# A change to a kernel

A Trainium2 kernel in raw Bass. Each change is traced through the code before it is run; then its result is given, and at the end why.

## The inputs

From the reference program:

~~~python
kernel_name = 'mk_gnn_preln_d1_gnn_r64_18f078'
_drawn_inputs = setup_inputs
def setup_inputs(seed: int=0):
    np.random.seed(seed)
    _w = jnp.asarray
    def _rec_inputs():
        import jax
        import jax.numpy as jnp
        _gk = jax.random.key(seed)
        x = -0.0003713 + 1 * jax.random.normal(jax.random.fold_in(_gk, 1), (50000, 256), jnp.float32)
        src = jax.random.randint(jax.random.fold_in(_gk, 2), (12500,), 0, 50000, jnp.int32)
        dst = jnp.minimum((50000 * jax.random.uniform(jax.random.fold_in(_gk, 3), (12500,)) ** 2.0).astype(jnp.int32), 49999)
        _o = jnp.argsort(dst, stable=True)
        src = src[_o]
        dst = dst[_o]
        edge_attr_256 = 9.41057e-06 + 1 * jax.random.normal(jax.random.fold_in(_gk, 11), (12500, 256), jnp.float32)
        return (x, src, dst, edge_attr_256)
    x, src, dst, edge_attr_256 = _rec_inputs()
    def _L0_gnn_setup():
        import jax, jax.numpy as jnp
        import numpy as np
        N, E, NIN, H, C = (50000, 12500, 256, 8, 32)
        HC = H * C
        key = jax.random.key(seed)
        ks = jax.random.split(key, 12)
        s = 0.05
        x = jax.random.normal(ks[0], (N, NIN), dtype=jnp.float32)
        edge_index = jax.random.randint(ks[1], (2, E), 0, N, dtype=jnp.int64)
        edge_attr = jax.random.normal(ks[2], (E, NIN), dtype=jnp.float32)
        Wq = jax.random.normal(ks[3], (NIN, HC), dtype=jnp.float32) * s
        bq = jax.random.normal(ks[4], (HC,), dtype=jnp.float32) * s
        Wk = jax.random.normal(ks[5], (NIN, HC), dtype=jnp.float32) * s
        bk = jax.random.normal(ks[6], (HC,), dtype=jnp.float32) * s
        Wv = jax.random.normal(ks[7], (NIN, HC), dtype=jnp.float32) * s
        bv = jax.random.normal(ks[8], (HC,), dtype=jnp.float32) * s
        We = jax.random.normal(ks[9], (NIN, HC), dtype=jnp.float32) * s
        Ws = jax.random.normal(ks[10], (NIN, HC), dtype=jnp.float32) * s
        bs = jax.random.normal(ks[11], (HC,), dtype=jnp.float32) * s
        return {'x': x, 'edge_index': edge_index, 'edge_attr': edge_attr, 'Wq': Wq, 'bq': bq, 'Wk': Wk, 'bk': bk, 'Wv': Wv, 'bv': bv, 'We': We, 'Ws': Ws, 'bs': bs}
    _L0_gnn_all = _L0_gnn_setup()
    _L0_gnn_in = {k: v for k, v in _L0_gnn_all.items() if k in ('Wq', 'bq', 'Wk', 'bk', 'Wv', 'bv', 'We', 'Ws', 'bs')}
    del _L0_gnn_all
    return {'x': x, 'src': src, 'dst': dst, 'edge_attr_256': edge_attr_256, 'L0_gnn_Wq': _L0_gnn_in['Wq'], 'L0_gnn_bq': _L0_gnn_in['bq'], 'L0_gnn_Wk': _L0_gnn_in['Wk'], 'L0_gnn_bk': _L0_gnn_in['bk'], 'L0_gnn_Wv': _L0_gnn_in['Wv'], 'L0_gnn_bv': _L0_gnn_in['bv'], 'L0_gnn_We': _L0_gnn_in['We'], 'L0_gnn_Ws': _L0_gnn_in['Ws'], 'L0_gnn_bs': _L0_gnn_in['bs']}
def setup_inputs(seed=0):
    import zlib
    import numpy as np
    out = dict(_drawn_inputs(seed))
    spreads = {}
    factors = {'L0_gnn_bq': 8.0, 'L0_gnn_Wk': 3.501, 'L0_gnn_bk': 8.0, 'L0_gnn_bv': 3.217}
    for name, (base, spread) in spreads.items():
        noise = np.random.default_rng([zlib.crc32(name.encode()), seed]).standard_normal(out[name].shape)
        drawn = base * np.exp(spread * noise) if base else spread * noise
        out[name] = jnp.asarray(drawn.astype(out[name].dtype))
    for name, factor in factors.items():
        out[name] = (out[name] * factor).astype(out[name].dtype)
    return out
~~~

## The kernel

This version passes the check below.

~~~python
from contextlib import ExitStack
import concourse.bass as bass
from concourse import mybir
F32 = mybir.dt.float32
I32 = mybir.dt.int32
BF16 = mybir.dt.bfloat16
ALU = mybir.AluOpType
ACT = mybir.ActivationFunctionType
AX = mybir.AxisListType
P = 128
def build(nc, x, src, dst, edge_attr, Wq, bq, Wk, bk, Wv, bv, We, Ws, bs, out):
    N, D = x.shape
    E = src.shape[0]
    C = 32
    H = D // C
    KC = D // P
    HD = C + 1
    SCALE = float(C) ** -0.5
    EPS = 1e-5
    JT = 4
    GROUP = JT * P
    TILES = -(-E // P)
    FULL = N // GROUP
    REST = N - FULL * GROUP
    RJ = 3
    RP = REST // RJ
    assert FULL == TILES - 1 and RP * RJ == REST and RP <= P and TILES % 2 == 0
    LAST_EDGES = E - (TILES - 1) * P
    PADDED = TILES * P
    PAD_DST = 1 << 16
    SKIP = 1 << 17
    NEG = -3.0e38
    APART = 2.0 ** 110
    assert N < PAD_DST
    dst_table = nc.dram_tensor("dst_table", (PADDED + 2,), F32, kind="Internal").ap()
    src_table = nc.dram_tensor("src_table", (PADDED,), I32, kind="Internal").ap()
    edge_table = nc.dram_tensor("edge_table", (PADDED,), I32, kind="Internal").ap()
    ctx = ExitStack()
    with ctx:
        def sb(name, shape, dt=F32):
            return ctx.enter_context(nc.sbuf_tensor(name, shape, dt))
        def sem(name):
            return ctx.enter_context(nc.semaphore(name))
        def sem2(name):
            return [sem(f"{name}{u}") for u in range(2)]
        w_qs = sb("w_qs", [P, KC, 2 * D])
        w_kv = sb("w_kv", [P, KC, 2 * D])
        w_e = sb("w_e", [P, KC, D])
        ones3 = sb("ones3", [3, P], BF16)
        bias_row = sb("bias_row", [1, 2 * D])
        bias_part = [sb(f"bias_part{k}", [1, 2 * D], BF16) for k in range(3)]
        bias3 = sb("bias3", [3, 2 * D], BF16)
        bs_all = sb("bs_all", [P, D])
        bvs_all = sb("bvs_all", [P, D])
        ident = sb("ident", [P, P])
        minus_half = sb("minus_half", [P, JT + 2])
        last_row = sb("last_row", [P, 1])
        raw_dst = sb("raw_dst", [TILES, P], I32)
        raw_src = sb("raw_src", [TILES, P], I32)
        raw_edge = sb("raw_edge", [TILES, P], I32)
        ends = sb("ends", [1, 2])
        scaled_dst = sb("scaled_dst", [TILES, P])
        table_i = sb("table_i", [TILES, 2, P], I32)
        table_f = sb("table_f", [TILES, 4, P])
        dst_col = sb("dst_col", [P, TILES + 1])
        same_next = sb("same_next", [P, TILES])
        dst_next = sb("dst_next", [P, TILES])
        gather_rows = sb("gather_rows", [P, TILES, 3], I32)
        scatter_rows = sb("scatter_rows", [P, TILES], I32)
        x_in = [sb(f"x_in{u}", [P, JT, D]) for u in range(2)]
        x_bs = [sb(f"x_bs{u}", [P, JT, D]) for u in range(2)]
        y_out = [sb(f"y_out{u}", [P, JT, D]) for u in range(2)]
        normed = [sb(f"normed{u}", [P, JT, D]) for u in range(2)]
        hT = [sb(f"hT{j}", [P, 2, KC, P]) for j in range(2)]
        rows_now = [sb(f"rows_now{u}", [P, 3], I32) for u in range(2)]
        x_src = [sb(f"x_src{u}", [P, D]) for u in range(2)]
        x_dst = [sb(f"x_dst{u}", [P, D]) for u in range(2)]
        e_in = [sb(f"e_in{u}", [P, D]) for u in range(2)]
        dst_row = [sb(f"dst_row{u}", [P, P + 2]) for u in range(2)]
        edge_normed = [sb(f"edge_normed{u}", [P, 2, D]) for u in range(2)]
        bn = sb("bn", [P, JT + 2, 6])
        stats = [sb(f"stats{u}", [P, JT + 2, 2]) for u in range(2)]
        var_eps = sb("var_eps", [P, JT + 2])
        shift = [sb(f"shift{u}", [P, JT + 2]) for u in range(2)]
        rstd = [sb(f"rstd{u}", [P, JT + 2]) for u in range(2)]
        hT_edge = sb("hT_edge", [P, 2, KC, P])
        eT = sb("eT", [P, KC, P])
        e_sb = sb("e_sb", [P, D])
        q_sb = sb("q_sb", [P, D])
        k_sb = sb("k_sb", [P, D])
        qk = sb("qk", [P, D])
        v_sb = sb("v_sb", [P, D])
        alpha = sb("alpha", [P, H])
        breaks = sb("breaks", [H, P + 1])
        run_max = [sb(f"run_max{u}", [H, P]) for u in range(2)]
        seg_max = sb("seg_max", [H, P])
        rise = sb("rise", [H, 1])
        below = sb("below", [P, H])
        weighted = sb("weighted", [P, H, HD])
        same = [sb(f"same{u}", [P, P]) for u in range(2)]
        carry_to = [sb(f"carry_to{u}", [P, P]) for u in range(2)]
        fade = sb("fade", [P, H])
        sums_sb = sb("sums_sb", [P, H, HD])
        carried = sb("carried", [P, H, HD])
        recip = sb("recip", [P, H])
        attn = sb("attn", [P, D])
        final = sb("final", [P, TILES, D])
        SLOTS = 7
        scatter_now = sb("scatter_now", [P, SLOTS], I32)
        assert TILES % SLOTS == 0 and SLOTS <= 2 * JT
        def staged(slot):
            return x_bs[slot // JT][:, slot % JT, :]
        def bank(name):
            return ctx.enter_context(nc.psum_tensor(name, [P, 512], F32))
        ps_hT_edge = bank("ps_hT_edge")
        ps_hT = bank("ps_hT")
        ps_y = [bank(f"ps_y{j}") for j in range(2)]
        ps_sums_bank = bank("ps_sums")
        ps_qs = bank("ps_qs")
        ps_kv = bank("ps_kv")
        ps_e = bank("ps_e")
        ps_sums = ps_sums_bank[:, 0:H * HD]
        ps_alphaT = ps_e[0:H, 0:P]
        ps_seg_max = ps_e[:, P:P + H]
        ps_rise = ps_e[:, P + H:P + 2 * H]
        ps_eT = ps_e[:, 0:D]
        ps_ev = ps_e[:, D:2 * D]
        ps_tab = ps_qs
        s_weights = sem("weights_loaded")
        s_bias = sem("biases_loaded")
        s_bias_in = sem("bias_row_loaded")
        s_bias_cut = sem("bias_parts_ready")
        s_bias3 = sem("bias3_ready")
        s_bvs = sem("bvs_ready")
        s_const = sem("const_ready")
        s_fill = sem("padding_filled")
        s_raw = sem("raw_indices_loaded")
        s_iota = sem("edge_numbers_ready")
        s_scaled = sem("scaled_dst_ready")
        s_tables = sem("tables_written")
        s_tab_in = sem("tables_loaded")
        s_tab_f = sem("tables_float")
        s_tab_T = sem("tables_transposed")
        s_cols = sem("index_columns_ready")
        s_same_next = sem("same_next_ready")
        s_x = sem2("x_arrived")
        s_row = sem2("dst_row_arrived")
        s_gath = sem2("gathered")
        s_store = sem2("y_stored")
        s_rows_now = sem("rows_now_ready")
        s_bn = sem("bn_ready")
        s_stats = sem("stats_ready")
        s_var = sem("var_eps_ready")
        s_rstd = sem("rstd_ready")
        s_shift = sem("shift_ready")
        s_norm = sem("normed_ready")
        s_edgeT = sem("edge_rows_transposed")
        s_eT = sem("edge_attr_transposed")
        s_nodeT = sem("node_rows_transposed")
        s_hT_edge = sem("hT_edge_ready")
        s_eTs = sem("eT_ready")
        s_hT = sem("hT_ready")
        s_proj = sem("projected")
        s_mm = sem("node_products_done")
        s_xbs = sem("x_bs_ready")
        s_y = sem("y_ready")
        s_e = sem("e_ready")
        s_q = sem("q_ready")
        s_k = sem("k_ready")
        s_qk = sem("qk_ready")
        s_v = sem("v_ready")
        s_part = sem("final_part_ready")
        s_alpha = sem("alpha_ready")
        s_break = sem("breaks_ready")
        s_same = sem("same_ready")
        s_alphaT = sem("alpha_transposed")
        s_run = sem("run_max_ready")
        s_seg = sem("seg_max_ready")
        s_rise = sem("rise_ready")
        s_back = sem("seg_max_back")
        s_below = sem("below_ready")
        s_exp = sem("exp_ready")
        s_fade = sem("fade_ready")
        s_weighted = sem("weighted_ready")
        s_carried = sem("carried_ready")
        s_sums = sem("sums_done")
        s_sums_sb = sem("sums_sb_ready")
        s_recip = sem("recip_ready")
        s_attn = sem("attn_ready")
        s_final = sem("final_ready")
        s_staged = sem("staged_ready")
        s_scat = [sem(f"scattered{k}") for k in range(SLOTS)]
        s_held = sem("waits_held")
        def nodes(n_is_last):
            return (RP, RJ) if n_is_last else (P, JT)
        def wait(eng, s, value):
            if isinstance(value, int) and value <= 0:
                return
            eng.wait_ge(s, value)
        def hold(eng):
            eng.sem_inc(s_held, 1)
        def loop(body, first_peeled=1, last_peeled=1):
            pairs = TILES // 2
            for i in range(first_peeled):
                for u in range(2):
                    body(2 * i + u, i, u)
            yield first_peeled, pairs - last_peeled
            for i in range(pairs - last_peeled, pairs):
                for u in range(2):
                    body(2 * i + u, i, u)
        def run(eng, body, first_peeled=1, last_peeled=1):
            for lo, hi in loop(body, first_peeled, last_peeled):
                with eng.Fori(lo, hi) as i:
                    for u in range(2):
                        body(i * 2 + u, i, u)
        x_groups = x[0:FULL * GROUP, :].rearrange("(g p j) d -> g p j d", p=P, j=JT)
        out_groups = out[0:FULL * GROUP, :].rearrange("(g p j) d -> g p j d", p=P, j=JT)
        x_rest = x[FULL * GROUP:N, :].rearrange("(p j) d -> p j d", j=RJ)
        out_rest = out[FULL * GROUP:N, :].rearrange("(p j) d -> p j d", j=RJ)
        block = ctx.enter_context(nc.Block())
        @block.sync
        def _(sp):
            def load_x(n, u):
                if isinstance(n, int) and n == FULL:
                    sp.dma_start(x_in[u][0:RP, 0:RJ, :], x_rest).then_inc(s_x[u], 16)
                else:
                    sp.dma_start(x_in[u][:, :, :], x_groups[n]).then_inc(s_x[u], 16)
            def load_row(n, u):
                sp.dma_start(dst_row[u][:, :], dst_table[bass.ds(n * P, P + 2)].partition_broadcast(P))\
                    .then_inc(s_row[u], 16)
            def store_y(n, u):
                if isinstance(n, int) and n == FULL:
                    sp.dma_start(out_rest, y_out[u][0:RP, 0:RJ, :]).then_inc(s_store[u], 16)
                else:
                    sp.dma_start(out_groups[n], y_out[u][:, :, :]).then_inc(s_store[u], 16)
            sp.wait_ge(s_fill, 4)
            full = (TILES - 1) * P
            for raw, given in ((raw_dst, dst), (raw_src, src)):
                sp.dma_start(raw[0:TILES - 1, :], given[0:full].rearrange("(t p) -> t p", p=P))\
                    .then_inc(s_raw, 16)
                sp.dma_start(raw[TILES - 1:TILES, 0:LAST_EDGES],
                             given[full:E].rearrange("(t p) -> t p", t=1)).then_inc(s_raw, 16)
            load_x(0, 0)
            load_x(1, 1)
            sp.wait_ge(s_raw, 64)
            sp.wait_ge(s_iota, 1)
            sp.wait_ge(s_scaled, 1)
            for table, raw in ((dst_table[1:PADDED + 1], scaled_dst), (src_table, raw_src),
                               (edge_table, raw_edge)):
                sp.dma_start(table.rearrange("(t p) -> t p", p=P), raw[:, :]).then_inc(s_tables, 16)
            sp.dma_start(dst_table[0:1].rearrange("(t p) -> t p", t=1), ends[:, 0:1]).then_inc(s_tables, 16)
            sp.dma_start(dst_table[PADDED + 1:PADDED + 2].rearrange("(t p) -> t p", t=1), ends[:, 1:2])\
                .then_inc(s_tables, 16)
            sp.wait_ge(s_tables, 80)
            for to, table in ((table_f[:, 0, :], dst_table[1:PADDED + 1]),
                              (table_f[:, 1, :], dst_table[2:PADDED + 2]),
                              (table_i[:, 0, :], src_table), (table_i[:, 1, :], edge_table)):
                sp.dma_start(to, table.rearrange("(t p) -> t p", p=P)).then_inc(s_tab_in, 16)
            load_row(0, 0)
            load_row(1, 1)
            for c in range(KC):
                for w, given in ((w_e[:, c, :], We), (w_qs[:, c, 0:D], Wq), (w_qs[:, c, D:2 * D], Ws),
                                 (w_kv[:, c, 0:D], Wk), (w_kv[:, c, D:2 * D], Wv)):
                    sp.dma_start(w, given[c * P:(c + 1) * P, :]).then_inc(s_weights, 16)
            def step(n, i, u):
                last = isinstance(n, int) and n == FULL
                if not (isinstance(n, int) and n + 2 > FULL):
                    sp.wait_ge(s_norm, n * 3 + 3)
                    hold(sp)
                    sp.wait_ge(s_xbs, n + 1)
                    hold(sp)
                    load_x(n + 2, u)
                    sp.wait_ge(s_same, n + 1)
                    hold(sp)
                    load_row(n + 2, u)
                sp.wait_ge(s_y, n * 2 + 2)
                hold(sp)
                store_y(n, u)
            run(sp, step, first_peeled=0, last_peeled=2)
            for u in range(2):
                sp.wait_ge(s_store[u], 16 * (TILES // 2))
        @block.gpsimd
        def _(pool):
            pool.memset(raw_dst[:, :], PAD_DST).then_inc(s_fill, 1)
            pool.memset(raw_src[:, :], 0).then_inc(s_fill, 1)
            pool.memset(ends[:, 0:1], -APART).then_inc(s_fill, 1)
            pool.memset(ends[:, 1:2], (PAD_DST + 1) * APART).then_inc(s_fill, 1)
            pool.iota(raw_edge[:, :], pattern=[[1, P]], base=0, channel_multiplier=P).then_inc(s_iota, 1)
            pool.memset(ident[:, :], 0.0).then_inc(s_const, 1)
            pool.memset(last_row[:, :], 1.0).then_inc(s_const, 1)
            pool.memset(minus_half[:, :], -0.5).then_inc(s_const, 1)
            pool.memset(sums_sb[:, :, :], 0.0).then_inc(s_const, 1)
            pool.wait_ge(s_const, 4)
            pool.affine_select(out=ident[:, :], in_=ident[:, :], compare_op=ALU.not_equal, fill=1.0,
                               base=0, pattern=[[-1, P]], channel_multiplier=1).then_inc(s_const, 1)
            pool.affine_select(out=last_row[:, :], in_=last_row[:, :], compare_op=ALU.is_ge, fill=0.0,
                               base=-(P - 1), pattern=[[0, 1]], channel_multiplier=1).then_inc(s_const, 1)
            pool.wait_ge(s_bias, 32)
            pool.tensor_tensor(bvs_all[:, :], bvs_all[:, :], bs_all[:, :], ALU.add).then_inc(s_bvs, 1)
            def rstd_of(n, u):
                pool.wait_ge(s_stats, n + 1)
                hold(pool)
                pool.tensor_scalar(var_eps[:, :], stats[u][:, :, 1], EPS, None, ALU.add).then_inc(s_var, 1)
                pool.wait_ge(s_var, n + 1)
                pool.tensor_tensor(rstd[u][:, :], var_eps[:, :], minus_half[:, :], ALU.pow)\
                    .then_inc(s_rstd, 1)
            def gather(n, i, u):
                pool.tensor_copy(rows_now[u][:, :], gather_rows[:, n, :]).then_inc(s_rows_now, 1)
                pool.wait_ge(s_rows_now, n + 1)
                hold(pool)
                for k, (to, table, count) in enumerate(((x_src[u], x, N), (x_dst[u], x, N),
                                                        (e_in[u], edge_attr, E))):
                    pool.indirect_dma_start(
                        out=to[:, :], out_offset=None, in_=table[:, :],
                        in_offset=bass.IndirectOffsetOnAxis(ap=rows_now[u][:, k:k + 1], axis=0),
                        bounds_check=count - 1, oob_is_err=False).then_inc(s_gath[u], 16)
            def x_and_bias(n, i, u):
                p, j = nodes(isinstance(n, int) and n == FULL)
                pool.wait_ge(s_x[u], i * 16 + 16)
                wait(pool, s_y, n * 2 - 2)
                pool.tensor_tensor(x_bs[u][0:p, 0:j, :], x_in[u][0:p, 0:j, :],
                                   bs_all[0:p, :].unsqueeze(1).to_broadcast([p, j, D]), ALU.add)\
                    .then_inc(s_xbs, 1)
            def carry(m, u):
                pool.wait_ge(s_fade, m + 1)
                wait(pool, s_sums_sb, m)
                pool.tensor_tensor(carried[:, :, :], sums_sb[:, :, :],
                                   fade[:, :].unsqueeze(2).to_broadcast([P, H, HD]), ALU.mult)\
                    .then_inc(s_carried, 1)
            def finish(m):
                pool.wait_ge(s_attn, m + 1)
                pool.wait_ge(s_part, m + 1)
                pool.tensor_tensor(final[:, m, :], final[:, m, :], attn[:, :], ALU.add).then_inc(s_final, 1)
            def step(n, i, u):
                first = isinstance(n, int) and n == 0
                last = isinstance(n, int) and n == TILES - 1
                if not first:
                    carry(n - 1, 1 - u)
                if not last:
                    rstd_of(n + 1, 1 - u)
                x_and_bias(n, i, u)
                if not (isinstance(n, int) and n + 2 > TILES - 1):
                    pool.wait_ge(s_norm, n * 3 + 1)
                    pool.wait_ge(s_eT, n + 1)
                    pool.wait_ge(s_part, n + 1)
                    gather(n + 2, i + 1, u)
                if not first:
                    finish(n - 1)
            pool.wait_ge(s_cols, 3)
            gather(0, 0, 0)
            gather(1, 0, 1)
            rstd_of(0, 0)
            run(pool, step)
            carry(TILES - 1, 1)
            finish(TILES - 1)
            for u in range(2):
                pool.wait_ge(s_store[u], 16 * (TILES // 2))
            with pool.Fori(0, TILES // SLOTS) as i:
                for k in range(SLOTS):
                    pool.wait_ge(s_staged, i * SLOTS + (k + 1))
                    hold(pool)
                    pool.indirect_dma_start(
                        out=out[:, :],
                        out_offset=bass.IndirectOffsetOnAxis(ap=scatter_now[:, k:k + 1], axis=0),
                        in_=staged(k), in_offset=None,
                        bounds_check=N - 1, oob_is_err=False).then_inc(s_scat[k], 16)
            for k in range(SLOTS):
                pool.wait_ge(s_scat[k], 16 * (TILES // SLOTS))
        @block.scalar
        def _(act):
            for b, given in ((bs_all, bs), (bvs_all, bv)):
                act.dma_start(b[:, :], given.partition_broadcast(P)).then_inc(s_bias, 16)
            for k, given in enumerate((bq, bk)):
                act.dma_start(bias_row[:, k * D:(k + 1) * D], given.rearrange("(a b) -> a b", a=1))\
                    .then_inc(s_bias_in, 16)
            act.wait_ge(s_bias_cut, 6)
            for k in range(3):
                act.dma_start(bias3[k:k + 1, :], bias_part[k][:, :]).then_inc(s_bias3, 16)
            def exps(m, u):
                act.wait_ge(s_below, m + 1)
                act.activation(weighted[:, :, C], below[:, :], ACT.Exp, scale=SCALE).then_inc(s_exp, 1)
                act.wait_ge(s_back, m + 1)
                act.activation(fade[:, :], ps_rise, ACT.Exp, scale=-SCALE).then_inc(s_fade, 1)
            def normalise_edges(n, u):
                act.wait_ge(s_shift, n + 1)
                wait(act, s_edgeT, n - 1)
                for k, rows in enumerate((x_src[u], x_dst[u])):
                    done = act.activation(edge_normed[u][:, k, :], rows[:, :], ACT.Relu,
                                          scale=rstd[u][:, k:k + 1], bias=shift[u][:, k:k + 1])
                done.then_inc(s_norm, 1)
            def normalise_nodes(n, u):
                p, tiles = nodes(isinstance(n, int) and n == FULL)
                wait(act, s_nodeT, n * 2 - 2)
                for j in range(JT):
                    if j < tiles:
                        done = act.activation(normed[u][0:p, j, :], x_in[u][0:p, j, :], ACT.Relu,
                                              scale=rstd[u][0:p, 2 + j:3 + j],
                                              bias=shift[u][0:p, 2 + j:3 + j])
                    if j % 2:
                        done.then_inc(s_norm, 1)
            def node_hT(n, j):
                act.wait_ge(s_nodeT, n * 2 + j + 1)
                wait(act, s_mm, n * 2 + j - 1)
                p, tiles = nodes(isinstance(n, int) and n == FULL)
                count = min(2, tiles - 2 * j)
                act.activation(hT[j][:, 0:count, :, 0:p],
                               ps_hT[:, :].rearrange("a (t c p) -> a t c p", t=2, c=KC)[:, 0:count, :, 0:p],
                               ACT.Copy).then_inc(s_hT, 1)
            def keep_sums(m):
                act.wait_ge(s_sums, m + 1)
                wait(act, s_attn, m)
                act.activation(sums_sb[:, :, :], ps_sums.rearrange("p (h c) -> p h c", c=HD),
                               ACT.Copy).then_inc(s_sums_sb, 1)
            def step(n, i, u):
                first = isinstance(n, int) and n == 0
                act.wait_ge(s_edgeT, n + 1)
                wait(act, s_proj, n * 3)
                act.activation(hT_edge[:, :, :, :],
                               ps_hT_edge[:, :].rearrange("a (t c p) -> a t c p", t=2, c=KC),
                               ACT.Copy).then_inc(s_hT_edge, 1)
                if not first:
                    exps(n - 1, 1 - u)
                node_hT(n, 0)
                act.wait_ge(s_proj, n * 3 + 1)
                wait(act, s_qk, n)
                act.activation(q_sb[:, :], ps_qs[:, 0:D], ACT.Copy).then_inc(s_q, 1)
                act.wait_ge(s_eT, n + 1)
                act.activation(eT[:, :, :], ps_eT.rearrange("a (c p) -> a c p", c=KC), ACT.Copy)\
                    .then_inc(s_eTs, 1)
                act.wait_ge(s_proj, n * 3 + 3)
                wait(act, s_v, n)
                act.activation(e_sb[:, :], ps_ev, ACT.Copy).then_inc(s_e, 1)
                node_hT(n, 1)
                last = isinstance(n, int) and n == TILES - 1
                if not last:
                    normalise_edges(n + 1, 1 - u)
                if not first:
                    keep_sums(n - 1)
                if not last:
                    normalise_nodes(n + 1, 1 - u)
            normalise_edges(0, 0)
            normalise_nodes(0, 0)
            run(act, step)
            exps(TILES - 1, 1)
            keep_sums(TILES - 1)
        @block.vector
        def _(dve):
            dve.memset(ones3[:, :], 1.0).then_inc(s_bias_cut, 1)
            dve.wait_ge(s_bias_in, 32)
            for k in range(3):
                if k:
                    dve.wait_ge(s_bias_cut, 2 * k)
                    dve.tensor_tensor(bias_row[:, :], bias_row[:, :], bias_part[k - 1][:, :], ALU.subtract)\
                        .then_inc(s_bias_cut, 1)
                    dve.wait_ge(s_bias_cut, 2 * k + 1)
                dve.tensor_copy(bias_part[k][:, :], bias_row[:, :]).then_inc(s_bias_cut, 1)
            dve.wait_ge(s_raw, 64)
            dve.tensor_scalar(scaled_dst[:, :], raw_dst[:, :], APART, None, ALU.mult).then_inc(s_scaled, 1)
            dve.wait_ge(s_tab_in, 64)
            dve.tensor_copy(table_f[:, 2:4, :], table_i[:, :, :]).then_inc(s_tab_f, 1)
            dve.wait_ge(s_tab_T, 1)
            cols = ps_tab[:, 0:4 * TILES].rearrange("p (k t) -> p k t", k=4)
            dve.memset(dst_col[:, 0:1], -APART)
            dve.tensor_copy(dst_col[:, 1:TILES + 1], cols[:, 0, :]).then_inc(s_same_next, 1)
            dve.tensor_copy(dst_next[:, :], cols[:, 1, :]).then_inc(s_same_next, 1)
            dve.tensor_copy(gather_rows[:, :, 0], cols[:, 2, :]).then_inc(s_cols, 1)
            dve.tensor_scalar(gather_rows[:, :, 1], cols[:, 0, :], 1 / APART, float(N - 1), ALU.mult, ALU.min)\
                .then_inc(s_cols, 1)
            dve.tensor_scalar(gather_rows[:, :, 2], cols[:, 3, :], float(E - 1), None, ALU.min)\
                .then_inc(s_cols, 1)
            dve.wait_ge(s_same_next, 2)
            dve.tensor_tensor(same_next[:, :], dst_col[:, 1:TILES + 1], dst_next[:, :], ALU.is_equal)\
                .then_inc(s_same_next, 1)
            dve.wait_ge(s_same_next, 3)
            dve.scalar_tensor_tensor(out=dst_next[:, :], in0=same_next[:, :], scalar=SKIP * APART,
                                     in1=dst_col[:, 1:TILES + 1], op0=ALU.mult, op1=ALU.add)\
                .then_inc(s_same_next, 1)
            dve.wait_ge(s_same_next, 4)
            dve.tensor_scalar(scatter_rows[:, :], dst_next[:, :], 1 / APART, None, ALU.mult)\
                .then_inc(s_cols, 1)
            def statistics(n, i, u):
                p, tiles = nodes(isinstance(n, int) and n == FULL)
                dve.wait_ge(s_gath[u], i * 48 + 48)
                dve.wait_ge(s_x[u], i * 16 + 16)
                dve.bn_stats(bn[:, 0, :], x_src[u][:, :])
                done = dve.bn_stats(bn[:, 1, :], x_dst[u][:, :])
                for j in range(tiles):
                    done = dve.bn_stats(bn[0:p, 2 + j, :], x_in[u][0:p, j, :])
                done.then_inc(s_bn, 1)
                dve.wait_ge(s_bn, n + 1)
                hold(dve)
                for j in range(JT + 2):
                    done = dve.bn_aggr(stats[u][:, j, :], bn[:, j, :])
                done.then_inc(s_stats, 1)
            def shifts(n, u):
                dve.wait_ge(s_rstd, n + 1)
                dve.scalar_tensor_tensor(out=shift[u][:, :], in0=stats[u][:, :, 0], scalar=-1.0,
                                         in1=rstd[u][:, :], op0=ALU.mult, op1=ALU.mult)\
                    .then_inc(s_shift, 1)
            def y_add(n, i, u, j):
                p, tiles = nodes(isinstance(n, int) and n == FULL)
                count = min(2, tiles - 2 * j)
                dve.wait_ge(s_mm, n * 2 + j + 1)
                if j == 0:
                    dve.wait_ge(s_xbs, n + 1)
                    if not (isinstance(i, int) and i == 0):
                        dve.wait_ge(s_store[u], i * 16)
                dve.tensor_tensor(y_out[u][0:p, 2 * j:2 * j + count, :],
                                  ps_y[j][0:p, 0:count * D].rearrange("p (t d) -> p t d", d=D),
                                  x_bs[u][0:p, 2 * j:2 * j + count, :], ALU.add).then_inc(s_y, 1)
            def head_dim(ap):
                return ap.rearrange("p (h c) -> p h c", c=C)
            def scores(n, i, u, more):
                dve.wait_ge(s_gath[u], i * 48 + 48)
                dve.wait_ge(s_q, n + 1)
                dve.tensor_tensor(final[:, n, :], ps_qs[:, D:2 * D], x_dst[u][:, :], ALU.add)\
                    .then_inc(s_part, 1)
                if more:
                    shifts(n + 1, 1 - u)
                dve.wait_ge(s_proj, n * 3 + 2)
                dve.wait_ge(s_e, n + 1)
                dve.tensor_tensor(k_sb[:, :], ps_kv[:, 0:D], e_sb[:, :], ALU.add).then_inc(s_k, 1)
                wait(dve, s_weighted, n)
                dve.tensor_tensor(v_sb[:, :], ps_kv[:, D:2 * D], e_sb[:, :], ALU.add).then_inc(s_v, 1)
                dve.wait_ge(s_k, n + 1)
                dve.tensor_tensor(qk[:, :], q_sb[:, :], k_sb[:, :], ALU.mult).then_inc(s_qk, 1)
                dve.wait_ge(s_qk, n + 1)
                dve.tensor_reduce(out=alpha[:, :], in_=head_dim(qk[:, :]), op=ALU.add, axis=AX.X)\
                    .then_inc(s_alpha, 1)
            def segments(n, i, u):
                dve.wait_ge(s_row[u], i * 16 + 16)
                row = dst_row[u]
                dve.tensor_tensor(breaks[:, :], row[0:H, 0:P + 1], row[0:H, 1:P + 2], ALU.subtract)\
                    .then_inc(s_break, 1)
                dve.tensor_scalar(carry_to[u][96:P, :], row[96:P, 1:P + 1], dst_col[96:P, bass.ds(n, 1)],
                                  last_row[96:P, :], ALU.is_equal, ALU.mult)
                dve.tensor_scalar(same[u][:, :], row[:, 1:P + 1], dst_col[:, bass.ds(n + 1, 1)], None,
                                  ALU.is_equal).then_inc(s_same, 1)
            def maxima(n, i, u):
                first = isinstance(n, int) and n == 0
                dve.wait_ge(s_break, n + 1)
                dve.wait_ge(s_alphaT, n + 1)
                before = 0.0 if first else run_max[1 - u][:, P - 1:P]
                dve.tensor_tensor_scan(run_max[u][:, :], breaks[:, 0:P], ps_alphaT, before,
                                       ALU.add, ALU.max).then_inc(s_run, 1)
                dve.wait_ge(s_run, n + 1)
                dve.tensor_tensor_scan(seg_max[:, ::-1], breaks[:, P:0:-1], run_max[u][:, ::-1], NEG,
                                       ALU.add, ALU.max).then_inc(s_seg, 1)
                dve.wait_ge(s_seg, n + 1)
                dve.tensor_scalar(rise[:, :], seg_max[:, 0:1], before, 0.0, ALU.subtract, ALU.max)\
                    .then_inc(s_rise, 1)
            def weigh(m):
                dve.wait_ge(s_exp, m + 1)
                dve.wait_ge(s_v, m + 1)
                dve.tensor_tensor(weighted[:, :, 0:C], head_dim(v_sb[:, :]),
                                  weighted[:, :, C:HD].to_broadcast([P, H, C]), ALU.mult)\
                    .then_inc(s_weighted, 1)
            def divide(m):
                sums = sums_sb[:, :, :]
                dve.wait_ge(s_sums_sb, m + 1)
                dve.reciprocal(recip[:, :], sums[:, :, C]).then_inc(s_recip, 1)
                dve.wait_ge(s_recip, m + 1)
                wait(dve, s_final, m)
                dve.tensor_tensor(head_dim(attn[:, :]), sums[:, :, 0:C],
                                  recip[:, :].unsqueeze(2).to_broadcast([P, H, C]), ALU.mult)\
                    .then_inc(s_attn, 1)
            def step(n, i, u):
                first = isinstance(n, int) and n == 0
                last = isinstance(n, int) and n == TILES - 1
                back = i if u else i - 1
                ahead = i + 1 if u else i
                if not first:
                    dve.wait_ge(s_back, n)
                    dve.tensor_tensor(below[:, :], alpha[:, :], ps_seg_max, ALU.subtract)\
                        .then_inc(s_below, 1)
                    y_add(n - 1, back, 1 - u, 1)
                if not last:
                    statistics(n + 1, ahead, 1 - u)
                if not first:
                    weigh(n - 1)
                segments(n, i, u)
                scores(n, i, u, not last)
                y_add(n, i, u, 0)
                maxima(n, i, u)
                if not first:
                    divide(n - 1)
            statistics(0, 0, 0)
            shifts(0, 0)
            run(dve, step)
            m = TILES - 1
            dve.wait_ge(s_back, m + 1)
            dve.tensor_tensor(below[:, :], alpha[:, :], ps_seg_max, ALU.subtract).then_inc(s_below, 1)
            y_add(m, TILES // 2 - 1, 1, 1)
            weigh(m)
            divide(m)
            dve.wait_ge(s_bvs, 1)
            dve.wait_ge(s_final, TILES)
            for u in range(2):
                dve.wait_ge(s_store[u], 16 * (TILES // 2))
            def stage(i, k):
                if not isinstance(i, int):
                    dve.wait_ge(s_scat[k], i * 16)
                t = i * SLOTS + k
                dve.tensor_tensor(staged(k), final[:, t, :], bvs_all[:, :], ALU.add)
                dve.tensor_copy(scatter_now[:, k:k + 1], scatter_rows[:, bass.ds(t, 1)]).then_inc(s_staged, 1)
            for k in range(SLOTS):
                stage(0, k)
            with dve.Fori(1, TILES // SLOTS) as i:
                for k in range(SLOTS):
                    stage(i, k)
        @block.tensor
        def _(pe):
            pe.wait_ge(s_const, 6)
            pe.wait_ge(s_tab_f, 1)
            for k in range(4):
                done = pe.transpose(ps_tab[:, k * TILES:(k + 1) * TILES], table_f[:, k, :],
                                    ident[0:TILES, 0:TILES])
            done.then_inc(s_tab_T, 1)
            pe.wait_ge(s_weights, 16 * 5 * KC)
            pe.wait_ge(s_bias3, 48)
            pe.wait_ge(s_cols, 4)
            def chunk(c):
                return slice(c * P, (c + 1) * P)
            def edge_transposes(n, i, u):
                pe.wait_ge(s_norm, n * 3 + 1)
                wait(pe, s_hT_edge, n)
                for k in range(2):
                    for c in range(KC):
                        at = (k * KC + c) * P
                        done = pe.transpose(ps_hT_edge[:, at:at + P], edge_normed[u][:, k, chunk(c)],
                                            ident[:, :])
                done.then_inc(s_edgeT, 1)
            def attr_transposes(n, i, u):
                pe.wait_ge(s_gath[u], i * 48 + 48)
                wait(pe, s_below, n)
                wait(pe, s_fade, n)
                for c in range(KC):
                    done = pe.transpose(ps_eT[:, c * P:(c + 1) * P], e_in[u][:, chunk(c)], ident[:, :])
                done.then_inc(s_eT, 1)
            def node_transposes(n, i, u, j):
                p, tiles = nodes(isinstance(n, int) and n == FULL)
                pe.wait_ge(s_norm, n * 3 + 2 + j)
                wait(pe, s_hT, n * 2 + j)
                for k in range(min(2, tiles - 2 * j)):
                    for c in range(KC):
                        at = (k * KC + c) * P
                        done = pe.transpose(ps_hT[:, at:at + p], normed[u][0:p, 2 * j + k, chunk(c)],
                                            ident[0:p, 0:p])
                done.then_inc(s_nodeT, 1)
            def node_products(n, i, u, j):
                p, tiles = nodes(isinstance(n, int) and n == FULL)
                pe.wait_ge(s_hT, n * 2 + j + 1)
                wait(pe, s_y, n * 2 + j - 1)
                for k in range(min(2, tiles - 2 * j)):
                    for c in range(KC):
                        done = pe.matmul(ps_y[j][0:p, k * D:(k + 1) * D], hT[j][:, k, c, 0:p],
                                         w_qs[:, c, D:2 * D], start=c == 0, stop=c == KC - 1)
                done.then_inc(s_mm, 1)
            def project_dst(n):
                pe.wait_ge(s_hT_edge, n + 1)
                wait(pe, s_part, n)
                for c in range(KC):
                    pe.matmul(ps_qs[:, :], hT_edge[:, 1, c, :], w_qs[:, c, :], start=c == 0, stop=False)
                pe.matmul(ps_qs[:, 0:D], ones3[:, :], bias3[:, 0:D], start=False, stop=True)\
                    .then_inc(s_proj, 1)
            def project_src(n):
                wait(pe, s_v, n)
                for c in range(KC):
                    pe.matmul(ps_kv[:, :], hT_edge[:, 0, c, :], w_kv[:, c, :], start=c == 0, stop=False)
                pe.matmul(ps_kv[:, 0:D], ones3[:, :], bias3[:, D:2 * D], start=False, stop=True)\
                    .then_inc(s_proj, 1)
            def project_attr(n):
                pe.wait_ge(s_eTs, n + 1)
                for c in range(KC):
                    done = pe.matmul(ps_ev, eT[:, c, :], w_e[:, c, :], start=c == 0, stop=c == KC - 1)
                done.then_inc(s_proj, 1)
            def segment_sums(m, u):
                pe.wait_ge(s_weighted, m + 1)
                pe.wait_ge(s_carried, m + 1)
                pe.wait_ge(s_same, m + 1)
                wait(pe, s_sums_sb, m)
                flat = "p h c -> p (h c)"
                pe.matmul(ps_sums, same[u][:, :], weighted[:, :, :].rearrange(flat), start=True, stop=False)
                pe.matmul(ps_sums, carry_to[u][96:P, :], carried[96:P, :, :].rearrange(flat),
                          start=False, stop=True).then_inc(s_sums, 1)
            def step(n, i, u):
                first = isinstance(n, int) and n == 0
                edge_transposes(n, i, u)
                node_transposes(n, i, u, 0)
                project_dst(n)
                attr_transposes(n, i, u)
                project_src(n)
                project_attr(n)
                node_transposes(n, i, u, 1)
                node_products(n, i, u, 0)
                if not first:
                    segment_sums(n - 1, 1 - u)
                pe.wait_ge(s_e, n + 1)
                pe.wait_ge(s_alpha, n + 1)
                pe.transpose(ps_alphaT, alpha[:, :], ident[:, :]).then_inc(s_alphaT, 1)
                node_products(n, i, u, 1)
                pe.wait_ge(s_rise, n + 1)
                hold(pe)
                pe.transpose(ps_seg_max, seg_max[:, :], ident[0:H, 0:H])
                pe.matmul(ps_rise, rise[:, 0:1].to_broadcast([H, P]), ident[0:H, 0:H],
                          start=True, stop=True).then_inc(s_back, 1)
            run(pe, step)
            segment_sums(TILES - 1, 1)
_INS = ["x", "src", "dst", "edge_attr_256", "L0_gnn_Wq", "L0_gnn_bq", "L0_gnn_Wk", "L0_gnn_bk",
        "L0_gnn_Wv", "L0_gnn_bv", "L0_gnn_We", "L0_gnn_Ws", "L0_gnn_bs"]
def kernel(**inputs):
    import numpy as _np
    import concourse.bacc as _bacc
    from concourse import mybir as _mybir
    from concourse.bass_utils import run_bass_kernel_spmd as _run
    nc = _bacc.Bacc("TRN2", target_bir_lowering=False, num_devices=1)
    arrays, args = {}, []
    for name in _INS:
        a = _np.ascontiguousarray(inputs[name])
        arrays[f"in_{name}"] = a
        args.append(nc.dram_tensor(f"in_{name}", a.shape, _mybir.dt.from_np(a.dtype), kind="ExternalInput").ap())
    args.append(nc.dram_tensor("out_rows", inputs["x"].shape, _mybir.dt.float32, kind="ExternalOutput").ap())
    build(nc, *args)
    r = _run(nc, [arrays], core_ids=[0])
    return r.results[0]["out_rows"]
~~~

## The check

Each version is built for the chip and then run in the instruction-level simulator with its race detector on. The run must end, and the outputs must be finite and agree with the reference within bounds. A version can fail by a data race, a semaphore race, a deadlock, NaN or inf, wrong values, a read of memory that it has not written, or a refusal by the build. The simulator fills memory that was never written with NaN and refuses most reads of bytes that still belong to an earlier tile.

## Change 1, to the kernel above

~~~diff
--- before.py
+++ after.py
@@ -335,17 +335,16 @@
                 first = isinstance(n, int) and n == 0
                 last = isinstance(n, int) and n == TILES - 1
                 if not first:
+                    finish(n - 1)
                     carry(n - 1, 1 - u)
+                x_and_bias(n, i, u)
                 if not last:
                     rstd_of(n + 1, 1 - u)
-                x_and_bias(n, i, u)
                 if not (isinstance(n, int) and n + 2 > TILES - 1):
                     pool.wait_ge(s_norm, n * 3 + 1)
                     pool.wait_ge(s_eT, n + 1)
                     pool.wait_ge(s_part, n + 1)
                     gather(n + 2, i + 1, u)
-                if not first:
-                    finish(n - 1)
             pool.wait_ge(s_cols, 3)
             gather(0, 0, 0)
             gather(1, 0, 1)
@@ -511,10 +510,6 @@
             def head_dim(ap):
                 return ap.rearrange("p (h c) -> p h c", c=C)
             def scores(n, i, u, more):
-                dve.wait_ge(s_gath[u], i * 48 + 48)
-                dve.wait_ge(s_q, n + 1)
-                dve.tensor_tensor(final[:, n, :], ps_qs[:, D:2 * D], x_dst[u][:, :], ALU.add)\
-                    .then_inc(s_part, 1)
                 if more:
                     shifts(n + 1, 1 - u)
                 dve.wait_ge(s_proj, n * 3 + 2)
@@ -578,6 +573,10 @@
                     statistics(n + 1, ahead, 1 - u)
                 if not first:
                     weigh(n - 1)
+                dve.wait_ge(s_gath[u], i * 48 + 48)
+                dve.wait_ge(s_q, n + 1)
+                dve.tensor_tensor(final[:, n, :], ps_qs[:, D:2 * D], x_dst[u][:, :], ALU.add)\
+                    .then_inc(s_part, 1)
                 segments(n, i, u)
                 scores(n, i, u, not last)
                 y_add(n, i, u, 0)
@@ -621,7 +620,7 @@
             pe.wait_ge(s_cols, 4)
             def chunk(c):
                 return slice(c * P, (c + 1) * P)
-            def edge_transposes(n, i, u):
+            def edge_transposes(n, u):
                 pe.wait_ge(s_norm, n * 3 + 1)
                 wait(pe, s_hT_edge, n)
                 for k in range(2):
@@ -647,11 +646,13 @@
                         done = pe.transpose(ps_hT[:, at:at + p], normed[u][0:p, 2 * j + k, chunk(c)],
                                             ident[0:p, 0:p])
                 done.then_inc(s_nodeT, 1)
-            def node_products(n, i, u, j):
+            def node_products(n, i, u, j, between=None):
                 p, tiles = nodes(isinstance(n, int) and n == FULL)
                 pe.wait_ge(s_hT, n * 2 + j + 1)
                 wait(pe, s_y, n * 2 + j - 1)
                 for k in range(min(2, tiles - 2 * j)):
+                    if k and between:
+                        between()
                     for c in range(KC):
                         done = pe.matmul(ps_y[j][0:p, k * D:(k + 1) * D], hT[j][:, k, c, 0:p],
                                          w_qs[:, c, D:2 * D], start=c == 0, stop=c == KC - 1)
@@ -685,7 +686,6 @@
                           start=False, stop=True).then_inc(s_sums, 1)
             def step(n, i, u):
                 first = isinstance(n, int) and n == 0
-                edge_transposes(n, i, u)
                 node_transposes(n, i, u, 0)
                 project_dst(n)
                 attr_transposes(n, i, u)
@@ -698,12 +698,14 @@
                 pe.wait_ge(s_e, n + 1)
                 pe.wait_ge(s_alpha, n + 1)
                 pe.transpose(ps_alphaT, alpha[:, :], ident[:, :]).then_inc(s_alphaT, 1)
-                node_products(n, i, u, 1)
+                last = isinstance(n, int) and n == TILES - 1
+                node_products(n, i, u, 1, None if last else lambda: edge_transposes(n + 1, 1 - u))
                 pe.wait_ge(s_rise, n + 1)
                 hold(pe)
                 pe.transpose(ps_seg_max, seg_max[:, :], ident[0:H, 0:H])
                 pe.matmul(ps_rise, rise[:, 0:1].to_broadcast([H, P]), ident[0:H, 0:H],
                           start=True, stop=True).then_inc(s_back, 1)
+            edge_transposes(0, 0)
             run(pe, step)
             segment_sums(TILES - 1, 1)
 _INS = ["x", "src", "dst", "edge_attr_256", "L0_gnn_Wq", "L0_gnn_bq", "L0_gnn_Wk", "L0_gnn_bk",
~~~

### Trace

1. Hunks in order.
   - Pool `step`: `finish(n - 1)` moves from the end to the front, ahead of `carry`, and `x_and_bias` moves ahead of `rstd_of`. Touches `final`, `carried`, `x_bs`, `var_eps`, `rstd`; semaphores `s_attn`, `s_part`, `s_final`, `s_carried`, `s_xbs`, `s_var`, `s_rstd`.
   - Vector: the `final[:, n, :]` add and its two waits leave `scores` and come ahead of `segments`. Touches `ps_qs`, `x_dst`, `s_part`.
   - Tensor: `edge_transposes` loses `i`. `node_products` gains `between`. The transposes of n+1 run inside `node_products(n, i, u, 1)`, and `edge_transposes(0, 0)` is peeled. Touches `ps_hT_edge`, `edge_normed`, `s_norm`, `s_hT_edge`, `s_edgeT`.

2. Pool, step 0. `first` holds, so neither `finish` nor `carry` runs. `x_and_bias(0)` waits `s_x[0] >= 16`, met by `load_x(0, 0)`. Then `rstd_of(1)` waits `s_stats >= 2`, given by `statistics(1)` in Vector step 0. The prologue's `rstd_of(0)` left `s_rstd` at 1, so it is now 2. `gather(2)` waits `s_norm >= 1`, `s_eT >= 1` and `s_part >= 1`, none of which needs a later Pool instruction. Step 0 completes.

3. Pool, step 1, the first trip of the `Fori`, n = 1. The first instruction is now in `finish(0)`: `pool.wait_ge(s_attn, m + 1)`, that is `s_attn >= 1`. Who raises it? Only `divide`: `.then_inc(s_attn, 1)`. `divide(0)` is called at the end of Vector step 1, after `scores(1, ...)` and `maxima(1, ...)`. Question: can Vector reach it while Pool stands there?

4. First path. Vector step 1 calls `scores(1, i, u, not last)`, and with `more` true that runs `shifts(2, 0)`: `dve.wait_ge(s_rstd, n + 1)`, that is `s_rstd >= 3`. `s_rstd` is raised only in `rstd_of`, and its third increment is `rstd_of(2)` in Pool step 1, behind `finish(0)`. Pool waits for `divide(0)`, Vector waits for `rstd_of(2)`, and each lies behind the other's wait. The cycle is closed.

5. Second path, independent of the first. `divide(0)` waits `s_sums_sb >= 1`, from `keep_sums(0)`, which waits `s_sums >= 1`, from `segment_sums(0)`, which has `pe.wait_ge(s_carried, m + 1)`, that is `s_carried >= 1`. Only `carry(0)` gives that, and in Pool step 1 it follows `finish(0)`. This is another cycle through four engines. Could a peeled instruction supply either count? `carry(TILES - 1, 1)` and `finish(TILES - 1)` come after the loop, and the prologue only runs `rstd_of(0, 0)`. Neither count is reached.

6. Is the wait before the cycle reachable, or does something fail earlier? The Vector move: `final` for n = 0 waits `s_gath[0] >= 48` and `s_q >= 1`. `s_q` comes from ACT step 0 after `node_hT(0, 0)` and `s_proj >= 1`; `project_dst(0)` waits `s_hT_edge >= 1` and no Vector result of step 0 after this point. At n = 1, `s_q >= 2` needs `exps(0)`, fed by `s_below`, `s_back` and `s_qk >= 1`, all issued earlier by Vector and Tensor. It closes.

7. Tensor move: does `edge_transposes(1, 1)` inside step 0 stall? It waits `s_norm >= 4` and `s_hT_edge >= 1`. The fourth `s_norm` is `normalise_edges(1)` in ACT step 0, after `node_hT(0, 1)` and `s_shift >= 2`. `shifts(1)` sits in `scores(0)` and has `s_rstd` 2 from step 2. `s_alphaT` is raised before it, so `maxima(0)` can run and raise `s_rise`. No stall.

8. Does the same move overwrite `ps_hT_edge` too early? `wait(pe, s_hT_edge, n)` with n = 1 requires ACT's copy of row 0. The `edge_normed[1]` read follows `s_norm >= 4`, raised by the second activation on an in-order ACT queue (the Trainium skill's PSUM page gives ScalarE strict FIFO). At the last n, `between` is None, and the count of one would skip it anyway. For other n the count is 2, so it runs once. Its bank differs from `ps_y[1]`, so the zero region of one start does not reach the other. It closes.

9. Weighing. The moved transposes and the moved `final` add hold. The front-placed `finish(n - 1)` waits for a result that needs `rstd_of(n + 1)` and `carry(n - 1)` from the same Pool stream, both behind it. This occurs at n = 1 on every schedule. The forecast is a hang in step 1, with Pool at `s_attn >= 1` and Vector at `s_rstd >= 3`.

Verdict before the run: it deadlocks (chance of passing: 2 in 100).

### Result

The version deadlocked.

~~~text
DeadlockException: Deadlock detected!
simulate(): machine quiescent with 6 timeline(s) still parked — deadlock:
  Core 0: DVE waits for PL, PL waits for DVE.
  The program has branches, so an instruction said to be still to come may never run.
  Core 0: DVE is stuck at I-875 (TensorScalarPtr, kernel.py:496): rstd_ready (Sem129) is 2 and must be >= 3. PL I-272 (TensorTensor, kernel.py:305) would add 1, but comes 6 instructions after I-262, where PL is stuck; 3 more instructions would add to it.
  Core 0: PL is stuck at I-262 (EventSemaphore, just before kernel.py:333): attn_ready (Sem164) is 0 and must be >= 1. DVE I-898 (TensorTensor, kernel.py:559) would add 1, but comes 13 instructions after I-875, where DVE is stuck; 5 more instructions would add to it.
  Core 0: ACT is stuck at I-563 (EventSemaphore, just before kernel.py:387): shift_ready (Sem130) is 2 and must be >= 3. DVE I-875 (TensorScalarPtr, kernel.py:496) would add 1, but DVE is stuck at it; 3 more instructions would add to it.
  Core 0: SP is stuck at I-133 (EventSemaphore, just before kernel.py:227): x_bs_ready (Sem140) is 1 and must be >= 2. PL I-267 (TensorTensor, kernel.py:321) would add 1, but comes 3 instructions after I-262, where PL is stuck; 4 more instructions would add to it.
  Core 0: PE is stuck at I-1441 (EventSemaphore, just before kernel.py:684): carried_ready (Sem160) is 0 and must be >= 1. PL I-265 (TensorTensor, kernel.py:327) would add 1, but comes 2 instructions after I-262, where PL is stuck; 5 more instructions would add to it.
~~~

## Trying a fix

Steps 3 and 4 found this fault: Pool at I-262 needs `attn_ready` 1, which DVE I-898 gives, while DVE at I-875 needs `rstd_ready` 3 from Pool I-272. Step 5's second cycle shows as PE at I-1441, with `carried_ready` 0 until Pool I-265.

~~~diff
--- before.py
+++ after.py
@@ -336,5 +336,4 @@
                 last = isinstance(n, int) and n == TILES - 1
                 if not first:
-                    finish(n - 1)
                     carry(n - 1, 1 - u)
                 x_and_bias(n, i, u)
@@ -346,4 +345,6 @@
                     pool.wait_ge(s_part, n + 1)
                     gather(n + 2, i + 1, u)
+                if not first:
+                    finish(n - 1)
             pool.wait_ge(s_cols, 3)
             gather(0, 0, 0)
~~~

`carry(n - 1)`, `x_and_bias(n)` and `rstd_of(n + 1)` now all precede `finish(n - 1)`, so both cycles open. `x_and_bias(n)` ahead of `rstd_of` needs only `s_y` 2n-2, from the start of Vector step n-1. The moved `final` add and the early edge transposes ran only briefly before the hang, so a later fault could still show. Their waits trace through without a cycle, and every overwrite keeps its wait. Chance of passing: 91 in 100.

The patched version passed the check.

The run confirms the order: with `finish(n - 1)` last in Pool `step`, the kernel ends and its values agree; the patched version was not run on a chip. This cures the fault. It gives up the early `finish`; a place after `rstd_of` and ahead of `gather` looks possible too, untested. The forecast's "needs only `s_y` 2n-2" is false: `x_and_bias` also waits `pool.wait_ge(s_x[u], i * 16 + 16)`. No run tested the other moves alone.

## Why change 1 failed

The rule is that a wait on an in-order stream must not need a result issued later in that same stream. Here `finish(n - 1)` waits for `divide(n - 1)`, which ends Vector step n and rests on that Pool step's `rstd_of(n + 1)` and `carry(n - 1)`. Before the change both stood ahead of `finish(n - 1)`, the last call of the step.

A chip would hang as well (not run): the waits are in the instruction streams, and the Trainium skill's page on debugging hangs lists unsatisfiable semaphore waits as a cause.

The trace in hindsight. The forecast was right. Steps 3 to 5 decided it, by the two counts and the second cycle. Step 5's "the prologue only runs `rstd_of(0, 0)`" is inexact: the prologue also runs `gather(0, 0, 0)` and `gather(1, 0, 1)`, which raise neither count. Step 3 is false in "the first trip of the `Fori`, n = 1": `run(pool, step)` uses `first_peeled=1`, and `loop` peels both u of pair 0, so n = 0 and n = 1 are unrolled and the `Fori` begins at n = 2. The wait order at n = 1 is unchanged by this. The pass of the patched version, which keeps the moved `final` add and the moved transposes, supports steps 6 to 8 in the simulator.

To carry over. When a wait is moved earlier on an in-order stream, trace its producer back, through the other engines too, and check that it needs nothing issued after the wait in that stream.
